# FitzHugh–Nagumo recurrence with attention and FFN: how GpSimd feeds the per-step drive to VectorE

A Trainium2 kernel in raw Bass, reviewed for correctness before it was run.

## The reference

~~~python
import numpy as np
import jax
import jax.numpy as jnp
def _softmax(x, axis=-1):
    return jax.nn.softmax(x, axis=axis)
def _gelu(x):
    return jax.nn.gelu(x, approximate=True)
def _silu(x):
    return jax.nn.silu(x)
def _sigmoid(x):
    return jax.nn.sigmoid(x)
def _layernorm(x, axis=-1, eps=1e-05):
    m = jnp.mean(x, axis=axis, keepdims=True)
    v = jnp.var(x, axis=axis, keepdims=True)
    return (x - m) / jnp.sqrt(v + eps)
def _scatter_add(tgt, idx, src, axis=0):
    return tgt.at[idx].add(src)
def _segment_sum(src, seg, n):
    return jax.ops.segment_sum(src, seg, n)
kernel_name = 'mk_adaln_attn_ffn_d1_seqx_r8_ec3b6a'
def setup_inputs(seed: int=0):
    np.random.seed(seed)
    _w = jnp.asarray
    def _rec_inputs():
        import jax
        import jax.numpy as jnp
        _rk = jax.random.key(seed)
        x = 8.748e-05 + 1 * jax.random.normal(jax.random.fold_in(_rk, 1), (8, 128, 256), jnp.float32)
        _lenS = 128 - jax.random.randint(jax.random.fold_in(_rk, 7), (8,), 0, max(1, 128 // 4) + 1, jnp.int32)
        _lenS2 = 128 - jax.random.randint(jax.random.fold_in(_rk, 8), (8,), 0, max(1, 128 // 4) + 1, jnp.int32)
        cond_2048 = -9.80646e-05 + 1.00041 * jax.random.normal(jax.random.fold_in(_rk, 11), (8, 256), jnp.float32)
        return (x, cond_2048)
    x, cond_2048 = _rec_inputs()
    def _L0_cond_setup():
        import jax, jax.numpy as jnp
        import numpy as np
        DT = 0.01
        EPSILON = 0.08
        ALPHA = 0.7
        BETA = 0.8
        CLAMP = 20.0
        B, T, N = (32, 128, 256)
        def _derivative(q, p, drive, coupling, bias):
            i_couple = jnp.tanh(q) @ coupling.T
            dq = q - q ** 3 / 3.0 - p + drive + i_couple + bias
            dp = EPSILON * (q + ALPHA - BETA * p)
            return (dq, dp)
        def _rk4_step(q, p, drive, coupling, bias):
            dq1, dp1 = _derivative(q, p, drive, coupling, bias)
            dq2, dp2 = _derivative(q + 0.5 * DT * dq1, p + 0.5 * DT * dp1, drive, coupling, bias)
            dq3, dp3 = _derivative(q + 0.5 * DT * dq2, p + 0.5 * DT * dp2, drive, coupling, bias)
            dq4, dp4 = _derivative(q + DT * dq3, p + DT * dp3, drive, coupling, bias)
            q_next = q + DT / 6.0 * (dq1 + 2 * dq2 + 2 * dq3 + dq4)
            p_next = p + DT / 6.0 * (dp1 + 2 * dp2 + 2 * dp3 + dp4)
            q_next = jnp.clip(q_next, -CLAMP, CLAMP)
            p_next = jnp.clip(p_next, -CLAMP, CLAMP)
            return (q_next, p_next)
        key = jax.random.key(seed)
        k1, k2, k3, k4 = jax.random.split(key, 4)
        return {'q0': jax.random.normal(k1, (B, N), dtype=jnp.float32), 'p0': jax.random.normal(k2, (B, N), dtype=jnp.float32), 'input_drive_seq': jax.random.normal(k3, (B, T, N), dtype=jnp.float32), 'coupling': jax.random.normal(k4, (N, N), dtype=jnp.float32) * 0.01, 'bias': jnp.zeros((N,), dtype=jnp.float32)}
    _L0_cond_all = _L0_cond_setup()
    _L0_cond_in = {k: v for k, v in _L0_cond_all.items() if k in ('coupling', 'bias')}
    del _L0_cond_all
    def _L0_attn_setup():
        import jax, jax.numpy as jnp
        import numpy as np
        HIDDEN = 256
        KEY = 256
        EPS = 1e-05
        key = jax.random.key(seed)
        k1, k2, k3 = jax.random.split(key, 3)
        B, S = (4, 256)
        x = jax.random.normal(k1, (B, S, HIDDEN), dtype=jnp.float32)
        bq = 1.0 / np.sqrt(HIDDEN)
        qkv = jax.random.uniform(k2, (HIDDEN, KEY * 3), minval=-bq, maxval=bq, dtype=jnp.float32)
        bo = 1.0 / np.sqrt(KEY)
        o_proj = jax.random.uniform(k3, (KEY, HIDDEN), minval=-bo, maxval=bo, dtype=jnp.float32)
        gamma = jnp.ones((HIDDEN,), dtype=jnp.float32)
        beta = jnp.zeros((HIDDEN,), dtype=jnp.float32)
        return {'x': x, 'qkv': qkv, 'o_proj': o_proj, 'gamma': gamma, 'beta': beta}
    _L0_attn_all = _L0_attn_setup()
    _L0_attn_in = {k: v for k, v in _L0_attn_all.items() if k in ('qkv', 'o_proj', 'gamma', 'beta')}
    del _L0_attn_all
    def _L0_cond2_setup():
        import math
        import jax, jax.numpy as jnp
        import numpy as np
        ENCODER_SIZE = 128
        NUM_HEADER = 16
        DK = ENCODER_SIZE // NUM_HEADER
        B, S = (4, 256)
        key = jax.random.key(seed)
        kx, km, kq, kk, kv, ko = jax.random.split(key, 6)
        x = jax.random.normal(kx, (B, ENCODER_SIZE, S), dtype=jnp.float32)
        mask = (jax.random.uniform(km, (B, S)) < 0.9).astype(jnp.float32)
        lim = math.sqrt(6.0 / (ENCODER_SIZE + DK))
        Wq = jax.random.uniform(kq, (NUM_HEADER, ENCODER_SIZE, DK), minval=-lim, maxval=lim, dtype=jnp.float32)
        Wk = jax.random.uniform(kk, (NUM_HEADER, ENCODER_SIZE, DK), minval=-lim, maxval=lim, dtype=jnp.float32)
        Wv = jax.random.uniform(kv, (NUM_HEADER, ENCODER_SIZE, DK), minval=-lim, maxval=lim, dtype=jnp.float32)
        limo = math.sqrt(6.0 / ENCODER_SIZE)
        Wo = jax.random.uniform(ko, (ENCODER_SIZE, ENCODER_SIZE), minval=-limo, maxval=limo, dtype=jnp.float32)
        return {'x': x, 'mask': mask, 'Wq': Wq, 'Wk': Wk, 'Wv': Wv, 'Wo': Wo}
    _L0_cond2_all = _L0_cond2_setup()
    _L0_cond2_in = {k: v for k, v in _L0_cond2_all.items() if k in ('Wq', 'Wk', 'Wv', 'Wo')}
    del _L0_cond2_all
    def _L0_ffn_setup():
        import jax, jax.numpy as jnp
        import numpy as np
        HIDDEN = 256
        INTER = 1024
        BATCH, LOCAL_SEQ = (2, 512)
        key = jax.random.key(seed)
        k1, k2, k3 = jax.random.split(key, 3)
        h_shard = jax.random.normal(k1, (BATCH, LOCAL_SEQ, HIDDEN), dtype=jnp.float32)
        w_gate_up = jax.random.normal(k2, (2 * INTER, HIDDEN), dtype=jnp.float32) * 0.02
        w_down = jax.random.normal(k3, (HIDDEN, INTER), dtype=jnp.float32) * 0.02
        return {'h_shard': h_shard, 'w_gate_up': w_gate_up, 'w_down': w_down}
    _L0_ffn_all = _L0_ffn_setup()
    _L0_ffn_in = {k: v for k, v in _L0_ffn_all.items() if k in ('w_gate_up', 'w_down')}
    del _L0_ffn_all
    return {'x': x, 'cond_2048': cond_2048, 'L0_cond_coupling': _L0_cond_in['coupling'], 'L0_cond_bias': _L0_cond_in['bias'], 'L0_attn_qkv': _L0_attn_in['qkv'], 'L0_attn_o_proj': _L0_attn_in['o_proj'], 'L0_attn_gamma': _L0_attn_in['gamma'], 'L0_attn_beta': _L0_attn_in['beta'], 'L0_cond2_Wq': _L0_cond2_in['Wq'], 'L0_cond2_Wk': _L0_cond2_in['Wk'], 'L0_cond2_Wv': _L0_cond2_in['Wv'], 'L0_cond2_Wo': _L0_cond2_in['Wo'], 'L0_ffn_w_gate_up': _L0_ffn_in['w_gate_up'], 'L0_ffn_w_down': _L0_ffn_in['w_down']}
def reference(x, cond_2048, L0_cond_coupling, L0_cond_bias, L0_attn_qkv, L0_attn_o_proj, L0_attn_gamma, L0_attn_beta, L0_cond2_Wq, L0_cond2_Wk, L0_cond2_Wv, L0_cond2_Wo, L0_ffn_w_gate_up, L0_ffn_w_down):
    import jax
    import jax.numpy as jnp
    def _L0_cond_ref(q0, p0, input_drive_seq, coupling, bias):
        import jax, jax.numpy as jnp
        import numpy as np
        DT = 0.01
        EPSILON = 0.08
        ALPHA = 0.7
        BETA = 0.8
        CLAMP = 20.0
        B, T, N = (32, 128, 256)
        def _derivative(q, p, drive, coupling, bias):
            i_couple = jnp.tanh(q) @ coupling.T
            dq = q - q ** 3 / 3.0 - p + drive + i_couple + bias
            dp = EPSILON * (q + ALPHA - BETA * p)
            return (dq, dp)
        def _rk4_step(q, p, drive, coupling, bias):
            dq1, dp1 = _derivative(q, p, drive, coupling, bias)
            dq2, dp2 = _derivative(q + 0.5 * DT * dq1, p + 0.5 * DT * dp1, drive, coupling, bias)
            dq3, dp3 = _derivative(q + 0.5 * DT * dq2, p + 0.5 * DT * dp2, drive, coupling, bias)
            dq4, dp4 = _derivative(q + DT * dq3, p + DT * dp3, drive, coupling, bias)
            q_next = q + DT / 6.0 * (dq1 + 2 * dq2 + 2 * dq3 + dq4)
            p_next = p + DT / 6.0 * (dp1 + 2 * dp2 + 2 * dp3 + dp4)
            q_next = jnp.clip(q_next, -CLAMP, CLAMP)
            p_next = jnp.clip(p_next, -CLAMP, CLAMP)
            return (q_next, p_next)
        drive_tbn = jnp.swapaxes(input_drive_seq, 0, 1)
        def scan_fn(carry, drive):
            q, p = carry
            q, p = _rk4_step(q, p, drive, coupling, bias)
            return ((q, p), q)
        (_, _), q_trace_tbn = jax.lax.scan(scan_fn, (q0, p0), drive_tbn)
        return jnp.swapaxes(q_trace_tbn, 0, 1)
    def _L0_attn_ref(x, qkv, o_proj, gamma, beta):
        import jax, jax.numpy as jnp
        import numpy as np
        HIDDEN = 256
        KEY = 256
        EPS = 1e-05
        residual = x
        mu = jnp.mean(x, axis=-1, keepdims=True)
        var = jnp.mean((x - mu) ** 2, axis=-1, keepdims=True)
        x_norm = (x - mu) / jnp.sqrt(var + EPS) * gamma + beta
        q = x_norm @ qkv[:, :KEY]
        k = x_norm @ qkv[:, KEY:2 * KEY]
        v = x_norm @ qkv[:, 2 * KEY:]
        scale = 1.0 / jnp.sqrt(jnp.float32(KEY))
        scores = jnp.einsum('bsk,btk->bst', q, k) * scale
        S_len = x.shape[1]
        causal = jnp.tril(jnp.ones((S_len, S_len), dtype=bool))
        scores = jnp.where(causal[None], scores, -jnp.inf)
        attn = jax.nn.softmax(scores, axis=-1)
        out = attn @ v
        out = out @ o_proj
        return out + residual
    def _L0_cond2_ref(x, mask, Wq, Wk, Wv, Wo):
        import math
        import jax, jax.numpy as jnp
        import numpy as np
        ENCODER_SIZE = 128
        NUM_HEADER = 16
        DK = ENCODER_SIZE // NUM_HEADER
        B, S = (4, 256)
        num_header = Wq.shape[0]
        dk = Wq.shape[2]
        sqrt_dk_inv = 1.0 / math.sqrt(dk)
        xt = jnp.transpose(x, (0, 2, 1))
        q = xt @ Wq[1]
        k = xt @ Wk[1]
        v = xt @ Wv[1]
        scores = jnp.einsum('bqd,bkd->bqk', q, k) * sqrt_dk_inv
        hmask = mask[:, None, :]
        vmask = mask[:, :, None]
        scores = scores * hmask + (1.0 - hmask) * -1e+30
        attn = jax.nn.softmax(scores, axis=2) * vmask
        head = attn @ v
        heads = jnp.tile(head, (1, 1, num_header))
        out = heads @ Wo
        return jnp.transpose(out, (0, 2, 1))
    def _L0_ffn_ref(h_shard, w_gate_up, w_down):
        import jax, jax.numpy as jnp
        import numpy as np
        HIDDEN = 256
        INTER = 1024
        BATCH, LOCAL_SEQ = (2, 512)
        batch, local_seq, hidden = h_shard.shape
        gate_up = jnp.einsum('bsh,oh->bso', h_shard, w_gate_up)
        gate, up = jnp.split(gate_up, 2, axis=-1)
        h = jax.nn.silu(gate) * up
        out = jnp.einsum('bsi,hi->bsh', h, w_down)
        return out
    x = x + _L0_attn_ref(_L0_cond_ref(cond_2048, cond_2048, x, L0_cond_coupling, L0_cond_bias), L0_attn_qkv, L0_attn_o_proj, L0_attn_gamma, L0_attn_beta)
    x = x + _L0_ffn_ref(_L0_cond2_ref(x, cond_2048, L0_cond2_Wq, L0_cond2_Wk, L0_cond2_Wv, L0_cond2_Wo), L0_ffn_w_gate_up, L0_ffn_w_down)
    return x
_drawn_inputs = setup_inputs
def setup_inputs(seed=0):
    import zlib
    import numpy as np
    out = dict(_drawn_inputs(seed))
    spreads = {'L0_cond_bias': (0.0, 0.1), 'L0_attn_gamma': (1.0, 0.2), 'L0_attn_beta': (0.0, 0.316)}
    factors = {}
    for name, (base, spread) in spreads.items():
        noise = np.random.default_rng([zlib.crc32(name.encode()), seed]).standard_normal(out[name].shape)
        drawn = base * np.exp(spread * noise) if base else spread * noise
        out[name] = jnp.asarray(drawn.astype(out[name].dtype))
    for name, factor in factors.items():
        out[name] = (out[name] * factor).astype(out[name].dtype)
    return out
~~~

## The kernel before

This version failed with a data race:

~~~text
RaceCondition: Single-core race (core 0)
WRITE(drive_now) without proper synchronization with prior op READ(drive_now) which is DVE instruction #59, but this WRITE is only synchronized with DVE instructions through #58.
Prior Instruction I-350 : DVE TensorScalarPtr wait:S[p_ready0]>=R[DVE_tmp_347] out=[dt.float32@gp_set:[[16, 128], [1, 16]]] in=[dt.float32@p1_set:[[16, 128], [1, 16]], -0.005, dt.float32@drive_now_set:[[16, 128], [1, 16]]] op0=AluOpType.mult reverse0=False op1=AluOpType.add reverse1=False apply_transpose=False is_tensor_scalar_addr=False is_scalar_tensor_tensor=True is_tensor_tensor_scan=False negate_second_output=False  update:S[gp_ready]++1
Current Instruction I-129 :  PL TensorCopy out=[dt.float32@drive_now_set:[[16, 128], [1, 16]]] in=[dt.float32@drive_set:R[Pool_tmp_134][[2048, 128], [1, 16]]]  update:S[drive_fed]++1
~~~

~~~python
from contextlib import ExitStack
import concourse.bass as bass
from concourse import mybir
P = 128
B, T, N = 8, 128, 256
NC = N // P
COLS = NC * B
TOK = B * T
HALF = 512
INTER = 1024
NJ = INTER // P
HEADS, DK = 16, 8
DT = 0.01
EPS_P = 0.08
ALPHA, BETA, CLAMP = 0.7, 0.8, 20.0
P_SHIFT = ALPHA / BETA
E2 = 0.5 * DT * EPS_P
LN_EPS = 1e-5
NEG = -1e30
MASKED = -3e38
STEP = [0.5 * DT, 0.5 * DT, DT, DT / 6.0]
LINEAR = [0.5 * DT, 0.5 * DT, DT, 1.0 / 3.0 + DT / 6.0]
CUBIC = [0.5 * DT / 3.0, 0.5 * DT / 3.0, DT / 3.0, DT / 18.0]
ALU = mybir.AluOpType
ACT = mybir.ActivationFunctionType
F32 = mybir.dt.float32
F16 = mybir.dt.float16
U32 = mybir.dt.uint32
AX_X = mybir.AxisListType.X
EXPONENT = 0x7F800000
def fhn_attention_ffn(nc, x_feat, x_tok, cond_feat, cond_row, coupling_t, bias, wq_t, wk_t, wv_t,
                      wo, gamma, beta, wq2_t, wk2_t, wv2_t, wo2, w_gate_up_t, w_down_t, out):
    with ExitStack() as ctx:
        def sb(name, shape, dt=F32):
            return ctx.enter_context(nc.sbuf_tensor(name, shape, dt))
        def sem(name):
            return ctx.enter_context(nc.semaphore(name))
        psum = ctx.enter_context(nc.psum_tensor("psum", [P, 8, HALF], F32))
        hid = sb("hid", [P, NJ, TOK])
        shared = hid[:, :, :].rearrange("p (a h) n -> p a (h n)", h=2)
        xf = shared[:, 0, :].rearrange("p (t c) -> p t c", c=COLS)
        qtok = shared[:, 1, :].rearrange("p (b n) -> p b n", b=B)
        xn = shared[:, 2, :].rearrange("p (b n) -> p b n", b=B)
        z = shared[:, 3, :].rearrange("p (c n) -> p c n", c=NC)
        xt = sb("xt", [P, B, N])
        cf = sb("cf", [P, COLS])
        ct = sb("ct", [P, NC, N])
        bias_sb = sb("bias_sb", [P, NC])
        wqt = sb("wqt", [P, NC, N])
        wkt = sb("wkt", [P, NC, N])
        wvt = sb("wvt", [P, NC, N])
        wo_sb = sb("wo_sb", [P, NC, N])
        gam = sb("gam", [P, NC])
        bet = sb("bet", [P, NC])
        hm = sb("hm", [P, B, N])
        wq2 = sb("wq2", [DK, P])
        wk2 = sb("wk2", [DK, P])
        wv2 = sb("wv2", [P, P])
        wo2_sb = sb("wo2_sb", [P, P])
        wgu = sb("wgu", [P, NC, 2 * INTER])
        wd = sb("wd", [P, NJ, N])
        ident = sb("ident", [P, P])
        causal = sb("causal", [P, T])
        cmax = sb("cmax", [P, 1])
        call = sb("call", [P, 1])
        cclip = sb("cclip", [P, 1])
        cexp = sb("cexp", [P, 1])
        cinv = sb("cinv", [P, 1])
        cscaled = sb("cscaled", [P, NC, N])
        c_hi = sb("c_hi", [P, NC, N], F16)
        c_lo = sb("c_lo", [P, NC, N], F16)
        gain = sb("gain", [P, 4])
        bias_d = sb("bias_d", [P, NC])
        drive = sb("drive", [P, T, COLS])
        q = sb("q", [P, 4, COLS])
        qc = sb("qc", [P, COLS])
        p1 = sb("p1", [P, COLS])
        pu = sb("pu", [P, COLS])
        ps_ = sb("ps_", [P, COLS])
        p2 = sb("p2", [P, COLS])
        p3 = sb("p3", [P, COLS])
        p4 = sb("p4", [P, COLS])
        y = sb("y", [P, 4, COLS])
        g = sb("g", [P, 4, COLS])
        bq = sb("bq", [P, COLS])
        gp = sb("gp", [P, COLS])
        w = sb("w", [P, 4, COLS])
        drive_now = sb("drive_now", [P, COLS])
        r3 = sb("r3", [P, COLS])
        v1 = sb("v1", [P, COLS])
        v2 = sb("v2", [P, COLS])
        v3 = sb("v3", [P, COLS])
        s1 = sb("s1", [P, COLS])
        s2 = sb("s2", [P, COLS])
        u = sb("u", [P, 4, COLS])
        base = sb("base", [P, 4, COLS])
        th = psum[:, 2, 0:COLS]
        th_hi = sb("th_hi", [P, COLS], F16)
        th_lo = sb("th_lo", [P, COLS], F16)
        trace = sb("trace", [P, T, COLS])
        wqk = sb("wqk", [P, NC, N])
        wvo = sb("wvo", [P, NC, N])
        resid = sb("resid", [P, B, N])
        stats = sb("stats", [P, B, 6])
        mv = sb("mv", [P, B, 2])
        vare = sb("vare", [P, B])
        std = sb("std", [P, B])
        rstd = sb("rstd", [P, B])
        xnt = sb("xnt", [P, NC, TOK])
        vo = sb("vo", [P, B, N])
        sm = sb("sm", [P, B, T])
        nmax = sb("nmax", [P, B])
        ex = sb("ex", [P, B, T])
        rsum = sb("rsum", [P, B])
        rinv = sb("rinv", [P, B])
        ext = sb("ext", [P, B, T])
        x1 = sb("x1", [P, B, N])
        a2 = sb("a2", [P, P])
        wvo2 = sb("wvo2", [P, P])
        km = sb("km", [P, B, N])
        x1h = sb("x1h", [P, B, N])
        z2 = sb("z2", [P, B, N])
        vo2 = sb("vo2", [P, B, NC, P])
        sm2 = sb("sm2", [P, 2, NC, N])
        max2 = sb("max2", [P, B, NC])
        nmax2 = sb("nmax2", [P, B, NC])
        ex2 = sb("ex2", [P, 2, NC, N])
        sum2 = sb("sum2", [P, B, NC])
        inv2 = sb("inv2", [P, B, NC])
        r2 = sb("r2", [P, B, NC])
        ext2 = sb("ext2", [P, 2, NC, N])
        ht = xnt
        sg = sb("sg", [P, 2, HALF])
        yout = xt
        ct_in = sem("ct_in")
        cond_in = sem("cond_in")
        bias_in = sem("bias_in")
        xf_in = sem("xf_in")
        attn_in = sem("attn_in")
        xt_in = sem("xt_in")
        hm_in = sem("hm_in")
        w2_in = sem("w2_in")
        ffn_in = sem("ffn_in")
        zeroed = sem("zeroed")
        consts = sem("consts")
        cmax_done = sem("cmax_done")
        call_done = sem("call_done")
        cprep = sem("cprep")
        c_split = sem("c_split")
        bias_done = sem("bias_done")
        drive_done = sem("drive_done")
        gain_done = sem("gain_done")
        q_ready = [sem(f"q_ready{s}") for s in range(4)]
        clip_ready = sem("clip_ready")
        pu_ready = sem("pu_ready")
        hi_ready = [sem(f"hi_ready{s}") for s in range(4)]
        tanh_ready = [sem(f"tanh_ready{s}") for s in range(4)]
        lo_ready = [sem(f"lo_ready{s}") for s in range(4)]
        coupled = [sem(f"coupled{s}") for s in range(4)]
        w_ready = [sem(f"w_ready{s}") for s in range(4)]
        u_ready = [sem(f"u_ready{s}") for s in range(4)]
        base_ready = [sem(f"base_ready{s}") for s in range(4)]
        p_ready = [sem(f"p_ready{s}") for s in range(4)]
        gp_ready = sem("gp_ready")
        s_ready = sem("s_ready")
        bq_ready = sem("bq_ready")
        drive_fed = sem("drive_fed")
        saved = sem("saved")
        folded = sem("folded")
        folded_out = sem("folded_out")
        km_done = sem("km_done")
        tq_ready = sem("tq_ready")
        tq_copied = sem("tq_copied")
        resid_done = sem("resid_done")
        stats_done = sem("stats_done")
        mv_done = sem("mv_done")
        var_done = sem("var_done")
        std_done = sem("std_done")
        rstd_done = sem("rstd_done")
        xn_done = sem("xn_done")
        xnt_psum = sem("xnt_psum")
        xnt_dve = sem("xnt_dve")
        xnt_act = sem("xnt_act")
        z_psum = sem("z_psum")
        z_dve = sem("z_dve")
        z_act = sem("z_act")
        vo_psum = sem("vo_psum")
        vo_dve = sem("vo_dve")
        vo_act = sem("vo_act")
        s_psum = sem("s_psum")
        sm_done = sem("sm_done")
        nmax_done = sem("nmax_done")
        ex_done = sem("ex_done")
        rinv_done = sem("rinv_done")
        ext_psum = sem("ext_psum")
        ext_dve = sem("ext_dve")
        ext_act = sem("ext_act")
        o_psum = sem("o_psum")
        x1_done = sem("x1_done")
        x1h_done = sem("x1h_done")
        z2_psum = sem("z2_psum")
        z2_dve = sem("z2_dve")
        z2_act = sem("z2_act")
        vo2_psum = sem("vo2_psum")
        vo2_dve = sem("vo2_dve")
        vo2_act = sem("vo2_act")
        s2_psum = sem("s2_psum")
        sm2_done = sem("sm2_done")
        nmax2_done = sem("nmax2_done")
        ex2_done = sem("ex2_done")
        inv2_done = sem("inv2_done")
        r2_done = sem("r2_done")
        ext2_psum = sem("ext2_psum")
        ext2_done = sem("ext2_done")
        h_psum = sem("h_psum")
        h_done = sem("h_done")
        gu_psum = sem("gu_psum")
        silu_done = sem("silu_done")
        hid_done = sem("hid_done")
        y_psum = sem("y_psum")
        y_done = sem("y_done")
        out_done = sem("out_done")
        block = ctx.enter_context(nc.Block())
        @block.sync
        def _(sp):
            sp.dma_start(ct[:, :, :], coupling_t).then_inc(ct_in, 16)
            sp.dma_start(cf[:, :], cond_feat).then_inc(cond_in, 16)
            sp.dma_start(bias_sb[:, :], bias).then_inc(bias_in, 16)
            sp.dma_start(xf[:, :, :], x_feat).then_inc(xf_in, 16)
            for dst, src in ((wqt, wq_t), (wkt, wk_t), (wvt, wv_t), (wo_sb, wo)):
                sp.dma_start(dst[:, :, :], src).then_inc(attn_in, 16)
            for dst, src in ((gam, gamma), (bet, beta)):
                sp.dma_start(dst[:, :], src).then_inc(attn_in, 16)
            sp.dma_start(wq2[:, :], wq2_t).then_inc(w2_in, 16)
            sp.dma_start(wk2[:, :], wk2_t).then_inc(w2_in, 16)
            sp.dma_start(wo2_sb[:, :], wo2).then_inc(w2_in, 16)
            for h in range(HEADS):
                sp.dma_start(wv2[h * DK:(h + 1) * DK, :], wv2_t).then_inc(w2_in, 16)
            sp.dma_start(hm[:, :, :].rearrange("p b n -> p (b n)"),
                         cond_row.partition_broadcast(P)).then_inc(hm_in, 16)
            sp.dma_start(xt[:, :, :], x_tok).then_inc(xt_in, 16)
            sp.dma_start(wgu[:, :, :], w_gate_up_t).then_inc(ffn_in, 16)
            sp.dma_start(wd[:, :, :], w_down_t).then_inc(ffn_in, 16)
            for b in range(B):
                sp.wait_ge(y_done, b + 1)
                sp.dma_start(out[b, :, :], yout[:, b, :]).then_inc(out_done, 16)
            sp.wait_ge(out_done, 16 * B)
        @block.gpsimd
        def _(pool):
            nc.gpsimd.memset(ident[:, :], 0.0).then_inc(zeroed, 1)
            nc.gpsimd.memset(causal[:, :], 0.0).then_inc(zeroed, 1)
            pool.wait_ge(cmax_done, 1)
            nc.gpsimd.partition_all_reduce(call[:, :], cmax[:, :], P,
                                           bass.bass_isa.ReduceOp.max).then_inc(call_done, 1)
            pool.wait_ge(zeroed, 2)
            nc.gpsimd.affine_select(out=ident[:, :], in_=ident[:, :], compare_op=ALU.not_equal, fill=1.0,
                                    base=0, pattern=[[-1, P]], channel_multiplier=1).then_inc(consts, 1)
            nc.gpsimd.affine_select(out=causal[:, :], in_=causal[:, :], compare_op=ALU.is_ge, fill=MASKED,
                                    base=0, pattern=[[-1, T]], channel_multiplier=1).then_inc(consts, 1)
            pool.wait_ge(hm_in, 16)
            nc.gpsimd.tensor_scalar(km[:, :, :], hm[:, :, :], -1.0, 1.0, ALU.mult, ALU.add).then_inc(km_done, 1)
            pool.wait_ge(km_done, 1)
            nc.gpsimd.tensor_scalar(km[:, :, :], km[:, :, :], NEG, 1.0, ALU.mult, ALU.mult).then_inc(km_done, 1)
            pool.sem_inc(saved, 1)
            pool.wait_ge(drive_done, 2)
            with pool.Fori(0, T) as t:
                pool.wait_ge(bq_ready, t + 1)
                nc.gpsimd.tensor_copy(drive_now[:, :], drive[:, bass.ds(t, 1), :].rearrange("p a c -> p (a c)"))\
                    .then_inc(drive_fed, 1)
                pool.wait_ge(clip_ready, t + 2)
                nc.gpsimd.tensor_copy(trace[:, bass.ds(t, 1), :].rearrange("p a c -> p (a c)"),
                                      qc[:, :]).then_inc(saved, 1)
            pool.wait_ge(xt_in, 16)
            for i in range(4):
                pool.wait_ge(tq_copied, i + 1)
                nc.gpsimd.tensor_tensor(resid[:, 2 * i:2 * i + 2, :], xt[:, 2 * i:2 * i + 2, :],
                                        qtok[:, 2 * i:2 * i + 2, :], ALU.add).then_inc(resid_done, 1)
        @block.scalar
        def _(act):
            act.wait_ge(xf_in, 16)
            act.wait_ge(bias_done, 2)
            for c in range(NC):
                nc.scalar.activation(drive[:, 0:T, c * B:(c + 1) * B], xf[:, :, c * B:(c + 1) * B],
                                     ACT.Identity, bias=bias_d[:, c:c + 1],
                                     scale=0.5 * DT).then_inc(drive_done, 1)
            with act.Fori(0, T) as t:
                for s in range(4):
                    act.wait_ge(q_ready[s], t + 1)
                    nc.scalar.activation(th_hi[:, :], q[:, s, :], ACT.Tanh).then_inc(hi_ready[s], 1)
                    nc.scalar.activation(th, q[:, s, :], ACT.Tanh).then_inc(tanh_ready[s], 1)
            for i in range(4):
                act.wait_ge(tq_ready, i + 1)
                nc.scalar.activation(qtok[:, 2 * i:2 * i + 2, :].rearrange("p a n -> p (a n)"),
                                     psum[:, i, :], ACT.Copy).then_inc(tq_copied, 1)
            act.wait_ge(var_done, 1)
            nc.scalar.activation(std[:, :], vare[:, :], ACT.Sqrt).then_inc(std_done, 1)
            act.wait_ge(attn_in, 16 * 6)
            for i in range(2):
                act.wait_ge(xnt_psum, i + 1)
                nc.scalar.activation(xnt[:, 1, i * HALF:(i + 1) * HALF], psum[:, 6 + i, :], ACT.Identity,
                                     bias=bet[:, 1:2], scale=gam[:, 1:2]).then_inc(xnt_act, 1)
            for i in range(2):
                act.wait_ge(z_psum, 2 * i + 2)
                nc.scalar.activation(z[:, 1, i * HALF:(i + 1) * HALF], psum[:, 2 + i, :],
                                     ACT.Copy).then_inc(z_act, 1)
            for i in range(2):
                act.wait_ge(vo_psum, 2 * i + 2)
                nc.scalar.activation(vo[:, 4 * i + 2:4 * i + 4, :].rearrange("p a n -> p (a n)"),
                                     psum[:, 5 + 2 * i, :], ACT.Copy).then_inc(vo_act, 1)
            for b in range(B):
                act.wait_ge(nmax_done, b // 4 + 1)
                nc.scalar.activation(ex[:, b, :], sm[:, b, :], ACT.Exp, bias=nmax[:, b:b + 1],
                                     accum_out=rsum[:, b:b + 1]).then_inc(ex_done, 1)
            act.wait_ge(ext_psum, 2)
            nc.scalar.activation(ext[:, 4:8, :].rearrange("p a n -> p (a n)"), psum[:, 3, :],
                                 ACT.Copy).then_inc(ext_act, 1)
            for i in range(4):
                act.wait_ge(z2_psum, i + 1)
                nc.scalar.activation(z2[:, 2 * i:2 * i + 2, :].rearrange("p a n -> p (a n)"),
                                     psum[:, i, :], ACT.Copy).then_inc(z2_act, 1)
            for i in range(4):
                act.wait_ge(vo2_psum, i + 1)
                nc.scalar.activation(vo2[:, 2 * i:2 * i + 2, :, :].rearrange("p a c n -> p (a c n)"),
                                     psum[:, 4 + i, :], ACT.Copy).then_inc(vo2_act, 1)
            for b in range(B):
                act.wait_ge(nmax2_done, b + 1)
                if b >= 2:
                    act.wait_ge(ext2_psum, b - 1)
                for c in range(NC):
                    nc.scalar.activation(ex2[:, b % 2, c, :], sm2[:, b % 2, c, :], ACT.Exp,
                                         bias=nmax2[:, b, c:c + 1],
                                         accum_out=sum2[:, b, c:c + 1]).then_inc(ex2_done, 1)
            for n in range(2 * NJ):
                act.wait_ge(gu_psum, n + 1)
                if n >= 2:
                    act.wait_ge(hid_done, n - 1)
                nc.scalar.activation(sg[:, n % 2, :], psum[:, 4 + 2 * (n % 2), :], ACT.Silu).then_inc(silu_done, 1)
        @block.vector
        def _(dve):
            stt = nc.vector.scalar_tensor_tensor
            dve.wait_ge(ct_in, 16)
            nc.vector.reduce_max(cmax[:, :], ct[:, :, :].rearrange("p c n -> p (c n)"), AX_X,
                                 apply_absolute_value=True).then_inc(cmax_done, 1)
            dve.wait_ge(bias_in, 16)
            nc.vector.tensor_scalar(bias_d[:, :], bias_sb[:, :], -P_SHIFT, 0.5 * DT, ALU.add,
                                    ALU.mult).then_inc(bias_done, 2)
            dve.wait_ge(call_done, 1)
            nc.vector.tensor_scalar(cclip[:, :], call[:, :], 2.0 ** -100, None, ALU.max).then_inc(cprep, 1)
            dve.wait_ge(cprep, 1)
            nc.vector.tensor_scalar(cexp[:, :].bitcast(U32), cclip[:, :].bitcast(U32), EXPONENT, None,
                                    ALU.bitwise_and).then_inc(cprep, 1)
            nc.vector.tensor_scalar(cinv[:, :].bitcast(U32), cclip[:, :].bitcast(U32), EXPONENT, EXPONENT,
                                    ALU.bitwise_and, ALU.bitwise_xor).then_inc(cprep, 1)
            dve.wait_ge(cprep, 3)
            nc.vector.tensor_scalar(cscaled[:, :, :], ct[:, :, :], cinv[:, 0:1], 2.0 ** 12, ALU.mult,
                                    ALU.mult).then_inc(cprep, 1)
            for s in range(4):
                last = nc.vector.tensor_scalar(gain[:, s:s + 1], cexp[:, :], STEP[s] * 2.0 ** -13, None, ALU.mult)
                last.then_inc(gain_done, 1)
            dve.wait_ge(cprep, 4)
            nc.vector.tensor_copy(c_hi[:, :, :], cscaled[:, :, :]).then_inc(cprep, 1)
            dve.wait_ge(cprep, 5)
            nc.vector.tensor_tensor(c_lo[:, :, :], cscaled[:, :, :], c_hi[:, :, :],
                                    ALU.subtract).then_inc(c_split, 1)
            dve.wait_ge(cond_in, 16)
            nc.vector.tensor_scalar(p1[:, :], cf[:, :], -P_SHIFT, None, ALU.add).then_inc(p_ready[0], 1)
            nc.vector.tensor_copy(qc[:, :], cf[:, :]).then_inc(clip_ready, 1)
            dve.sem_inc(pu_ready, 1)
            nc.vector.tensor_copy(q[:, 0, :], cf[:, :]).then_inc(q_ready[0], 1)
            dve.sem_inc(bq_ready, 1)
            dve.wait_ge(gain_done, 4)
            dve.wait_ge(drive_fed, 1)
            def axpy(dst, a, scalar, b, op1=ALU.add):
                return stt(out=dst, in0=a, scalar=scalar, in1=b, op0=ALU.mult, op1=op1)
            def square(s, qs):
                return stt(out=w[:, s, :], in0=qs, scalar=CUBIC[s], in1=qs, op0=ALU.mult,
                           op1=ALU.mult).then_inc(w_ready[s], 1)
            def cubic(s, qs, t):
                dve.wait_ge(w_ready[s], t + 1)
                stt(out=u[:, s, :], in0=w[:, s, :], scalar=LINEAR[s], in1=qs, op0=ALU.subtract,
                    op1=ALU.mult).then_inc(u_ready[s], 1)
            def split_tanh(s, t):
                dve.wait_ge(tanh_ready[s], t + 1)
                nc.vector.tensor_tensor(th_lo[:, :], th, th_hi[:, :], ALU.subtract).then_inc(lo_ready[s], 1)
            def sum_base(s, t):
                dve.wait_ge(u_ready[s], t + 1)
                axpy(base[:, s, :], g[:, s, :], 1.0 / 3.0 if s == 3 else 1.0, u[:, s, :],
                     ALU.subtract).then_inc(base_ready[s], 1)
            def add_coupling(s, t):
                dve.wait_ge(coupled[s], t + 1)
                stt(out=q[:, (s + 1) % 4, :].rearrange("p (c b) -> p c b", c=NC), in0=psum[:, 0:NC, 0:B],
                    scalar=gain[:, s:s + 1], in1=base[:, s, :].rearrange("p (c b) -> p c b", c=NC),
                    op0=ALU.mult, op1=ALU.add).then_inc(q_ready[(s + 1) % 4], 1)
            def stage_one_inputs(t):
                dve.wait_ge(p_ready[0], t + 1)
                axpy(gp[:, :], p1[:, :], -0.5 * DT, drive_now[:, :]).then_inc(gp_ready, 1)
                dve.wait_ge(clip_ready, t + 1)
                square(0, qc[:, :])
                dve.wait_ge(gp_ready, t + 1)
                nc.vector.tensor_tensor(g[:, 0, :], gp[:, :], qc[:, :], ALU.add)
            with dve.Fori(0, T) as t:
                stage_one_inputs(t)
                split_tanh(0, t)
                cubic(0, qc[:, :], t)
                axpy(y[:, 0, :], p1[:, :], -BETA, qc[:, :])
                sum_base(0, t)
                dve.wait_ge(base_ready[0], t + 1)
                nc.vector.tensor_tensor(bq[:, :], qc[:, :], drive_now[:, :], ALU.add).then_inc(bq_ready, 1)
                add_coupling(0, t)
                axpy(p2[:, :], y[:, 0, :], E2, p1[:, :])
                dve.wait_ge(q_ready[1], t + 1)
                square(1, q[:, 1, :])
                axpy(g[:, 1, :], y[:, 0, :], -0.5 * DT * E2, g[:, 0, :])
                axpy(v1[:, :], qc[:, :], -2.0, bq[:, :])
                cubic(1, q[:, 1, :], t)
                split_tanh(1, t)
                axpy(y[:, 1, :], p2[:, :], -BETA, q[:, 1, :])
                sum_base(1, t)
                axpy(r3[:, :], bq[:, :], 2.0, qc[:, :], ALU.subtract)
                dve.wait_ge(base_ready[1], t + 1)
                nc.vector.tensor_tensor(v2[:, :], v1[:, :], q[:, 1, :], ALU.add)
                add_coupling(1, t)
                axpy(p3[:, :], y[:, 1, :], E2, p1[:, :]).then_inc(p_ready[2], 1)
                dve.wait_ge(q_ready[2], t + 1)
                square(2, q[:, 2, :])
                axpy(s1[:, :], y[:, 1, :], 2.0, y[:, 0, :])
                dve.wait_ge(p_ready[2], t + 1)
                axpy(g[:, 2, :], p3[:, :], -DT, r3[:, :])
                cubic(2, q[:, 2, :], t)
                split_tanh(2, t)
                axpy(y[:, 2, :], p3[:, :], -BETA, q[:, 2, :])
                sum_base(2, t)
                dve.wait_ge(base_ready[2], t + 1)
                axpy(v3[:, :], q[:, 2, :], 2.0, v2[:, :])
                add_coupling(2, t)
                axpy(s2[:, :], y[:, 2, :], 2.0, s1[:, :]).then_inc(s_ready, 1)
                axpy(p4[:, :], y[:, 2, :], 2.0 * E2, p1[:, :]).then_inc(p_ready[3], 1)
                dve.wait_ge(q_ready[3], t + 1)
                square(3, q[:, 3, :])
                dve.wait_ge(s_ready, t + 1)
                axpy(ps_[:, :], s2[:, :], DT * EPS_P / 6.0, p1[:, :])
                dve.wait_ge(p_ready[3], t + 1)
                axpy(g[:, 3, :], p4[:, :], -0.5 * DT, v3[:, :])
                cubic(3, q[:, 3, :], t)
                split_tanh(3, t)
                dve.wait_ge(saved, t + 1)
                axpy(y[:, 3, :], p4[:, :], -BETA, q[:, 3, :])
                sum_base(3, t)
                dve.wait_ge(base_ready[3], t + 1)
                axpy(pu[:, :], y[:, 3, :], DT * EPS_P / 6.0, ps_[:, :]).then_inc(pu_ready, 1)
                add_coupling(3, t)
                dve.wait_ge(pu_ready, t + 2)
                nc.vector.tensor_scalar(p1[:, :], pu[:, :], -CLAMP - P_SHIFT, CLAMP - P_SHIFT, ALU.max,
                                        ALU.min).then_inc(p_ready[0], 1)
                dve.wait_ge(q_ready[0], t + 2)
                nc.vector.tensor_scalar(qc[:, :], q[:, 0, :], -CLAMP, CLAMP, ALU.max,
                                        ALU.min).then_inc(clip_ready, 1)
            dve.wait_ge(folded, 1)
            nc.vector.tensor_copy(wqk[:, :, :].rearrange("p c n -> p (c n)"), psum[:, 4, :]).then_inc(folded_out, 1)
            nc.vector.tensor_copy(wvo[:, :, :].rearrange("p c n -> p (c n)"), psum[:, 5, :]).then_inc(folded_out, 1)
            nc.vector.tensor_scalar(a2[:, :], psum[:, 6, 0:P], DK ** -0.5, None, ALU.mult)
            nc.vector.tensor_copy(wvo2[:, :], psum[:, 6, P:2 * P]).then_inc(folded_out, 1)
            for b in range(B):
                dve.wait_ge(tq_copied, b // 2 + 1)
                nc.vector.bn_stats(stats[:, b, :], qtok[:, b, :]).then_inc(stats_done, 1)
            for b in range(B):
                dve.wait_ge(stats_done, b + 1)
                nc.vector.bn_aggr(mv[:, b, :], stats[:, b, :]).then_inc(mv_done, 1)
            dve.wait_ge(mv_done, B)
            nc.vector.tensor_scalar(vare[:, :], mv[:, :, 1], LN_EPS, None, ALU.add).then_inc(var_done, 1)
            dve.wait_ge(std_done, 1)
            nc.vector.reciprocal(rstd[:, :], std[:, :]).then_inc(rstd_done, 1)
            dve.wait_ge(rstd_done, 1)
            for b in range(B):
                nc.vector.tensor_scalar(xn[:, b, :], qtok[:, b, :], mv[:, b, 0:1], rstd[:, b:b + 1],
                                        ALU.subtract, ALU.mult).then_inc(xn_done, 1)
            dve.wait_ge(attn_in, 16 * 6)
            for i in range(2):
                dve.wait_ge(xnt_psum, i + 1)
                nc.vector.tensor_scalar(xnt[:, 0, i * HALF:(i + 1) * HALF], psum[:, 4 + i, :], gam[:, 0:1],
                                        bet[:, 0:1], ALU.mult, ALU.add).then_inc(xnt_dve, 1)
            for i in range(2):
                dve.wait_ge(z_psum, 2 * i + 1)
                nc.vector.tensor_copy(z[:, 0, i * HALF:(i + 1) * HALF], psum[:, i, :]).then_inc(z_dve, 1)
            for i in range(2):
                dve.wait_ge(vo_psum, 2 * i + 1)
                nc.vector.tensor_copy(vo[:, 4 * i:4 * i + 2, :].rearrange("p a n -> p (a n)"),
                                      psum[:, 4 + 2 * i, :]).then_inc(vo_dve, 1)
            dve.wait_ge(consts, 2)
            for i in range(2):
                dve.wait_ge(s_psum, i + 1)
                stt(out=sm[:, 4 * i:4 * i + 4, :], in0=psum[:, i, :].rearrange("p (a n) -> p a n", a=4),
                    scalar=float(N) ** -0.5, in1=causal[:, None, :].to_broadcast([P, 4, T]), op0=ALU.mult,
                    op1=ALU.add).then_inc(sm_done, 1)
                dve.wait_ge(sm_done, i + 1)
                nc.vector.tensor_reduce(nmax[:, 4 * i:4 * i + 4], sm[:, 4 * i:4 * i + 4, :], AX_X, ALU.max,
                                        negate=True).then_inc(nmax_done, 1)
            dve.wait_ge(ex_done, B)
            nc.vector.reciprocal(rinv[:, :], rsum[:, :]).then_inc(rinv_done, 1)
            dve.wait_ge(ext_psum, 1)
            nc.vector.tensor_copy(ext[:, 0:4, :].rearrange("p a n -> p (a n)"), psum[:, 2, :]).then_inc(ext_dve, 1)
            dve.wait_ge(rinv_done, 1)
            dve.wait_ge(resid_done, 4)
            for b in range(B):
                dve.wait_ge(o_psum, b // 2 + 1)
                stt(out=x1[:, b, :], in0=psum[:, 4 + b // 2, (b % 2) * N:(b % 2 + 1) * N], scalar=rinv[:, b:b + 1],
                    in1=resid[:, b, :], op0=ALU.mult, op1=ALU.add).then_inc(x1_done, 1)
            dve.wait_ge(hm_in, 16)
            for b in range(B):
                dve.wait_ge(x1_done, b + 1)
                nc.vector.tensor_tensor(x1h[:, b, :], x1[:, b, :], hm[:, b, :], ALU.mult).then_inc(x1h_done, 1)
            dve.wait_ge(km_done, 2)
            def masked_max(b):
                dve.wait_ge(s2_psum, b + 1)
                if b >= 2:
                    dve.wait_ge(ex2_done, 2 * (b - 1))
                for c in range(NC):
                    nc.vector.tensor_tensor_reduce(out=sm2[:, b % 2, c, :], in0=psum[:, b % 2, c * N:(c + 1) * N],
                                                   in1=km[:, b, :], scale=1.0, scalar=MASKED, op0=ALU.add,
                                                   op1=ALU.max, accum_out=max2[:, b, c:c + 1]).then_inc(sm2_done, 1)
                dve.wait_ge(sm2_done, 2 * (b + 1))
                nc.vector.tensor_scalar(nmax2[:, b, :], max2[:, b, :], -1.0, None, ALU.mult).then_inc(nmax2_done, 1)
            def turned(b):
                dve.wait_ge(ext2_psum, b + 1)
                nc.vector.tensor_copy(ext2[:, b % 2, :, :].rearrange("p c n -> p (c n)"),
                                      psum[:, 2, :]).then_inc(ext2_done, 1)
                nc.vector.reciprocal(inv2[:, b, :], sum2[:, b, :]).then_inc(inv2_done, 1)
                dve.wait_ge(inv2_done, b + 1)
                nc.vector.tensor_tensor(r2[:, b, :], inv2[:, b, :],
                                        cf[:, :].rearrange("p (c b) -> p b c", c=NC)[:, b, :],
                                        ALU.mult).then_inc(r2_done, 1)
            def weighed(b):
                dve.wait_ge(h_psum, b + 1)
                dve.wait_ge(r2_done, b + 1)
                nc.vector.tensor_tensor(ht[:, :, b * P:(b + 1) * P],
                                        psum[:, 3, 0:2 * P].rearrange("p (c e) -> p c e", c=NC),
                                        r2[:, b, :, None].to_broadcast([P, NC, P]), ALU.mult).then_inc(h_done, 1)
            def gated(n):
                dve.wait_ge(silu_done, n + 1)
                j, half = n % NJ, n // NJ
                nc.vector.tensor_tensor(hid[:, j, half * HALF:(half + 1) * HALF], sg[:, n % 2, :],
                                        psum[:, 5 + 2 * (n % 2), :], ALU.mult).then_inc(hid_done, 1)
            def finish(b):
                dve.wait_ge(y_psum, b // 2 + 1)
                nc.vector.tensor_tensor(yout[:, b, :], psum[:, b // 2, (b % 2) * N:(b % 2 + 1) * N],
                                        x1[:, b, :], ALU.add).then_inc(y_done, 1)
            masked_max(0)
            masked_max(1)
            for b in range(B):
                turned(b)
                if b + 2 < B:
                    masked_max(b + 2)
                weighed(b)
            for half in range(2):
                for j in range(NJ):
                    gated(half * NJ + j)
                for b in range(4 * half, 4 * half + 4):
                    finish(b)
        @block.tensor
        def _(pe):
            mm = nc.tensor.matmul
            pe.wait_ge(c_split, 1)
            def couple(m, part, th_part, start, stop):
                for k in range(NC):
                    last = mm(psum[:, m, 0:B], part[:, k, m * P:(m + 1) * P], th_part[:, k * B:(k + 1) * B],
                              start=(start and k == 0), stop=(stop and k == NC - 1))
                return last
            with pe.Fori(0, T) as t:
                for s in range(4):
                    pe.wait_ge(hi_ready[s], t + 1)
                    for m in range(NC):
                        couple(m, c_hi, th_hi, True, False)
                        couple(m, c_lo, th_hi, False, False)
                    pe.wait_ge(lo_ready[s], t + 1)
                    for m in range(NC):
                        last = couple(m, c_hi, th_lo, False, True)
                    last.then_inc(coupled[s], 1)
            pe.wait_ge(consts, 1)
            pe.wait_ge(saved, T + 1)
            pe.wait_ge(q_ready[0], T + 1)
            for b in range(B):
                for c in range(NC):
                    last = nc.tensor.transpose(psum[:, b // 2, (b % 2) * N + c * P:(b % 2) * N + (c + 1) * P],
                                               trace[:, :, c * B + b], ident[:, :])
                if b % 2:
                    last.then_inc(tq_ready, 1)
            pe.wait_ge(attn_in, 16 * 6)
            for i, (left, right) in enumerate(((wqt, wkt), (wvt, wo_sb))):
                for m in range(NC):
                    for k in range(NC):
                        last = mm(psum[:, 4 + i, m * N:(m + 1) * N], left[:, k, m * P:(m + 1) * P], right[:, k, :],
                                  start=(k == 0), stop=(k == NC - 1))
            pe.wait_ge(w2_in, 16 * (3 + HEADS))
            mm(psum[:, 6, 0:P], wq2[:, :], wk2[:, :], start=True, stop=True)
            mm(psum[:, 6, P:2 * P], wv2[:, :], wo2_sb[:, :], start=True, stop=True).then_inc(folded, 1)
            pe.wait_ge(folded_out, 3)
            for b in range(B):
                pe.wait_ge(xn_done, b + 1)
                for c in range(NC):
                    last = nc.tensor.transpose(psum[:, 4 + 2 * c + b // 4, (b % 4) * P:(b % 4 + 1) * P],
                                               xn[:, b, c * P:(c + 1) * P], ident[:, :])
                if b % 4 == 3:
                    last.then_inc(xnt_psum, 1)
            pe.wait_ge(tq_copied, 4)
            for i in range(2):
                pe.wait_ge(xnt_dve, i + 1)
                pe.wait_ge(xnt_act, i + 1)
                for m in range(NC):
                    for k in range(NC):
                        last = mm(psum[:, 2 * m + i, :], wqk[:, k, m * P:(m + 1) * P],
                                  xnt[:, k, i * HALF:(i + 1) * HALF], start=(k == 0), stop=(k == NC - 1))
                    last.then_inc(z_psum, 1)
            for b in range(B):
                for k in range(NC):
                    last = mm(psum[:, 4 + b // 2, (b % 2) * N:(b % 2 + 1) * N], xnt[:, k, b * P:(b + 1) * P],
                              wvo[:, k, :], start=(k == 0), stop=(k == NC - 1))
                if b % 2:
                    last.then_inc(vo_psum, 1)
            pe.wait_ge(z_dve, 2)
            pe.wait_ge(z_act, 2)
            for b in range(B):
                for k in range(NC):
                    last = mm(psum[:, b // 4, (b % 4) * T:(b % 4 + 1) * T], z[:, k, b * P:(b + 1) * P],
                              xnt[:, k, b * P:(b + 1) * P], start=(k == 0), stop=(k == NC - 1))
                if b % 4 == 3:
                    last.then_inc(s_psum, 1)
            for b in range(B):
                pe.wait_ge(ex_done, b + 1)
                last = nc.tensor.transpose(psum[:, 2 + b // 4, (b % 4) * T:(b % 4 + 1) * T], ex[:, b, :], ident[:, :])
                if b % 4 == 3:
                    last.then_inc(ext_psum, 1)
            pe.wait_ge(vo_dve, 2)
            pe.wait_ge(vo_act, 2)
            for b in range(B):
                if b % 4 == 0:
                    pe.wait_ge((ext_dve, ext_act)[b // 4], 1)
                last = mm(psum[:, 4 + b // 2, (b % 2) * N:(b % 2 + 1) * N], ext[:, b, :], vo[:, b, :],
                          start=True, stop=True)
                if b % 2:
                    last.then_inc(o_psum, 1)
            pe.wait_ge(sm_done, 2)
            for i in range(4):
                pe.wait_ge(x1_done, 2 * i + 2)
                mm(psum[:, i, :], a2[:, :], x1[:, 2 * i:2 * i + 2, :].rearrange("p a n -> p (a n)"),
                   start=True, stop=True).then_inc(z2_psum, 1)
            pe.wait_ge(x1_done, B)
            for b in range(B):
                for c in range(NC):
                    last = mm(psum[:, 4 + b // 2, (b % 2) * N + c * P:(b % 2) * N + (c + 1) * P],
                              x1[:, b, c * P:(c + 1) * P], wvo2[:, :], start=True, stop=True)
                if b % 2:
                    last.then_inc(vo2_psum, 1)
            def scores2(b):
                if b == 0:
                    pe.wait_ge(z2_act, 4)
                else:
                    pe.wait_ge(sm2_done, max(2 * (b - 1), 0))
                pe.wait_ge(x1h_done, b + 1)
                for c in range(NC):
                    last = mm(psum[:, b % 2, c * N:(c + 1) * N], z2[:, b, c * P:(c + 1) * P], x1h[:, b, :],
                              start=True, stop=True)
                last.then_inc(s2_psum, 1)
            def turn2(b):
                pe.wait_ge(ex2_done, 2 * b + 2)
                if b >= 1:
                    pe.wait_ge(ext2_done, b)
                for c in range(NC):
                    for k in range(NC):
                        last = nc.tensor.transpose(psum[:, 2, k * N + c * P:k * N + (c + 1) * P],
                                                   ex2[:, b % 2, c, k * P:(k + 1) * P], ident[:, :])
                last.then_inc(ext2_psum, 1)
            def weigh2(b):
                pe.wait_ge(ext2_done, b + 1)
                if b == 0:
                    pe.wait_ge(vo2_act, 4)
                else:
                    pe.wait_ge(h_done, b)
                for c in range(NC):
                    for k in range(NC):
                        last = mm(psum[:, 3, c * P:(c + 1) * P], ext2[:, b % 2, k, c * P:(c + 1) * P],
                                  vo2[:, b, k, :], start=(k == 0), stop=(k == NC - 1))
                last.then_inc(h_psum, 1)
            scores2(0)
            scores2(1)
            for b in range(B):
                turn2(b)
                if b + 2 < B:
                    scores2(b + 2)
                weigh2(b)
            pe.wait_ge(ffn_in, 32)
            pe.wait_ge(h_done, B)
            for half in range(2):
                for j in range(NJ):
                    n = half * NJ + j
                    if n >= 2:
                        pe.wait_ge(hid_done, n - 1)
                    for gu in range(2):
                        for k in range(NC):
                            last = mm(psum[:, 4 + 2 * (n % 2) + gu, :],
                                      wgu[:, k, gu * INTER + j * P:gu * INTER + (j + 1) * P],
                                      ht[:, k, half * HALF:(half + 1) * HALF],
                                      start=(k == 0), stop=(k == NC - 1))
                    last.then_inc(gu_psum, 1)
                pe.wait_ge(hid_done, NJ * (half + 1))
                for b in range(4 * half, 4 * half + 4):
                    for j in range(NJ):
                        last = mm(psum[:, b // 2, (b % 2) * N:(b % 2 + 1) * N], hid[:, j, b * P:(b + 1) * P],
                                  wd[:, j, :], start=(j == 0), stop=(j == NJ - 1))
                    if b % 2:
                        last.then_inc(y_psum, 1)
def kernel(x, cond_2048, L0_cond_coupling, L0_cond_bias, L0_attn_qkv, L0_attn_o_proj, L0_attn_gamma,
           L0_attn_beta, L0_cond2_Wq, L0_cond2_Wk, L0_cond2_Wv, L0_cond2_Wo, L0_ffn_w_gate_up, L0_ffn_w_down):
    import numpy as np
    import concourse.bacc as bacc
    from concourse.bass_utils import run_bass_kernel_spmd
    def chunks(a):
        a = np.asarray(a)
        a = a.reshape(a.shape[0] // P, P, *a.shape[1:])
        return np.ascontiguousarray(np.moveaxis(a, 0, 1))
    x = np.asarray(x)
    cond = np.asarray(cond_2048)
    qkv = np.asarray(L0_attn_qkv)
    arrays = {
        "x_feat": np.ascontiguousarray(x.reshape(B, T, NC, P).transpose(3, 1, 2, 0).reshape(P, T, COLS)),
        "x_tok": np.ascontiguousarray(x.transpose(1, 0, 2)),
        "cond_feat": np.ascontiguousarray(cond.reshape(B, NC, P).transpose(2, 1, 0).reshape(P, COLS)),
        "cond_row": np.ascontiguousarray(cond.reshape(B * N)),
        "coupling_t": chunks(np.asarray(L0_cond_coupling).T),
        "bias": chunks(L0_cond_bias),
        "wq_t": chunks(qkv[:, 0:N].T),
        "wk_t": chunks(qkv[:, N:2 * N].T),
        "wv_t": chunks(qkv[:, 2 * N:3 * N].T),
        "wo": chunks(L0_attn_o_proj),
        "gamma": chunks(L0_attn_gamma),
        "beta": chunks(L0_attn_beta),
        "wq2_t": np.ascontiguousarray(np.asarray(L0_cond2_Wq)[1].T),
        "wk2_t": np.ascontiguousarray(np.asarray(L0_cond2_Wk)[1].T),
        "wv2_t": np.ascontiguousarray(np.asarray(L0_cond2_Wv)[1].T),
        "wo2": np.ascontiguousarray(np.asarray(L0_cond2_Wo)),
        "w_gate_up_t": chunks(np.asarray(L0_ffn_w_gate_up).T),
        "w_down_t": chunks(np.asarray(L0_ffn_w_down).T),
    }
    nc = bacc.Bacc("TRN2", target_bir_lowering=False, num_devices=1)
    args = [nc.dram_tensor(f"in_{k}", a.shape, mybir.dt.from_np(a.dtype), kind="ExternalInput").ap()
            for k, a in arrays.items()]
    out = nc.dram_tensor("out_y", (B, T, N), F32, kind="ExternalOutput").ap()
    fhn_attention_ffn(nc, *args, out)
    result = run_bass_kernel_spmd(nc, [{f"in_{k}": a for k, a in arrays.items()}], core_ids=[0])
    return result.results[0]["out_y"]
~~~

## The change

GpSimd copies one time step of the precomputed `drive` into the fixed buffer `drive_now`, so that VectorE reads it at a static address in every trip. The copy now runs one step ahead. Step 0 is loaded before the loop, and trip t loads step t + 1 once `bq`, the last reader of step t, has finished. VectorE waits for the new step in the middle of its trip, and a zeroed extra row in `drive` gives the last trip something to copy.

~~~diff
--- before.py
+++ after.py
@@ -70,9 +70,9 @@
         c_hi = sb("c_hi", [P, NC, N], F16)
         c_lo = sb("c_lo", [P, NC, N], F16)
         gain = sb("gain", [P, 4])
         bias_d = sb("bias_d", [P, NC])
-        drive = sb("drive", [P, T, COLS])
+        drive = sb("drive", [P, T + 1, COLS])
         q = sb("q", [P, 4, COLS])
         qc = sb("qc", [P, COLS])
         p1 = sb("p1", [P, COLS])
         pu = sb("pu", [P, COLS])
@@ -261,12 +261,14 @@
             nc.gpsimd.tensor_scalar(km[:, :, :], hm[:, :, :], -1.0, 1.0, ALU.mult, ALU.add).then_inc(km_done, 1)
             pool.wait_ge(km_done, 1)
             nc.gpsimd.tensor_scalar(km[:, :, :], km[:, :, :], NEG, 1.0, ALU.mult, ALU.mult).then_inc(km_done, 1)
             pool.sem_inc(saved, 1)
-            pool.wait_ge(drive_done, 2)
+            nc.gpsimd.memset(drive[:, T, :], 0.0).then_inc(drive_done, 1)
+            pool.wait_ge(drive_done, 3)
+            nc.gpsimd.tensor_copy(drive_now[:, :], drive[:, 0, :]).then_inc(drive_fed, 1)
             with pool.Fori(0, T) as t:
                 pool.wait_ge(bq_ready, t + 1)
-                nc.gpsimd.tensor_copy(drive_now[:, :], drive[:, bass.ds(t, 1), :].rearrange("p a c -> p (a c)"))\
+                nc.gpsimd.tensor_copy(drive_now[:, :], drive[:, bass.ds(t + 1, 1), :].rearrange("p a c -> p (a c)"))\
                     .then_inc(drive_fed, 1)
                 pool.wait_ge(clip_ready, t + 2)
                 nc.gpsimd.tensor_copy(trace[:, bass.ds(t, 1), :].rearrange("p a c -> p (a c)"),
                                       qc[:, :]).then_inc(saved, 1)
@@ -366,9 +368,8 @@
             nc.vector.tensor_scalar(p1[:, :], cf[:, :], -P_SHIFT, None, ALU.add).then_inc(p_ready[0], 1)
             nc.vector.tensor_copy(qc[:, :], cf[:, :]).then_inc(clip_ready, 1)
             dve.sem_inc(pu_ready, 1)
             nc.vector.tensor_copy(q[:, 0, :], cf[:, :]).then_inc(q_ready[0], 1)
-            dve.sem_inc(bq_ready, 1)
             dve.wait_ge(gain_done, 4)
             dve.wait_ge(drive_fed, 1)
             def axpy(dst, a, scalar, b, op1=ALU.add):
                 return stt(out=dst, in0=a, scalar=scalar, in1=b, op0=ALU.mult, op1=op1)
@@ -427,8 +428,9 @@
                 dve.wait_ge(p_ready[2], t + 1)
                 axpy(g[:, 2, :], p3[:, :], -DT, r3[:, :])
                 cubic(2, q[:, 2, :], t)
                 split_tanh(2, t)
+                dve.wait_ge(drive_fed, t + 2)
                 axpy(y[:, 2, :], p3[:, :], -BETA, q[:, 2, :])
                 sum_base(2, t)
                 dve.wait_ge(base_ready[2], t + 1)
                 axpy(v3[:, :], q[:, 2, :], 2.0, v2[:, :])
~~~

## The check

The check is the build for the chip, then a run in the instruction-level simulator with its race detector on. The run must end, and the outputs must be finite and agree with the reference within bounds. The ways it can end:

A. it passes
B. a data race: two accesses to the same memory (SBUF, PSUM or DRAM) that nothing orders, a PSUM bank conflict among them
C. a semaphore race: a wait that different increments can meet, or an increment or clear that is not ordered with a wait and can change what the wait sees
D. deadlock or hang: instructions wait on each other for ever, whether the build finds the cycle, the simulator stops, or the run times out
E. NaN or inf turns up in an output or on the way
F. wrong values: finite, but they differ from the reference by more than the check allows
G. a read of memory that was never written or still holds another tile's data, or an access out of bounds
H. the build refuses the kernel: no space, an operand or instruction that the hardware rules do not allow, or a check of the builder such as low-precision accumulation
I. the chip stops the program with an error

## The review, before the run

**`drive_now`, the buffer that raced.** Pool is the only writer. VectorE reads it twice per trip: `axpy(gp[:, :], p1[:, :], -0.5 * DT, drive_now[:, :])` and the `bq` add.
- The reported read, DVE #59, is the first instruction of trip 1. About 15 instructions precede the loop and 43 make up a trip. The old loop had no wait on `drive_fed`, so trip 1 could read before Pool wrote.
- Write after read: Pool trip t waits `bq_ready >= t + 1`. The initial `sem_inc` is gone, so only `bq` of trips 0..t can reach that count. `gp` precedes `bq` on VectorE, so both reads of step t are covered.
- Read after write: Pool has raised `drive_fed` to t + 2 after trip t (1 before the loop, then one per trip). VectorE waits `dve.wait_ge(drive_fed, t + 2)` in trip t, ahead of `gp` in trip t + 1. The first trip is covered by `dve.wait_ge(drive_fed, 1)`.
- Values: step 0 before the loop and `bass.ds(t + 1, 1)` inside give trip t the row t.

**Deadlock.** In VectorE trip t, `bq` comes before the new wait, so Pool's copy can start. Pool enters trip t after `clip_ready >= t + 1`, which is raised at the end of VectorE trip t - 1. `saved >= t + 1` needs only Pool trip t - 1. No cycle.

**`drive_done`.** It now has two sources: two ACT increments and one Pool memset. The only wait is for 3, the total, so no subset can satisfy it. This counter is the place that deserves the least trust, because two engines raise it in no fixed order.

**The extra row.** The memset writes `drive[:, T, :]`, offsets 2048 to 2063. ACT writes `0:T`, offsets up to 2047, so the two do not overlap. The last copy reads row T = 128 of 129. It is initialised, and its result is never used.

**Space.** The tensors sum to about 210,440 bytes per partition, of which the change adds 64. The Trainium skill's SBUF page gives about 208 KiB (212,992) usable. It fits with modest padding.

**Cross-trip hazards that the earlier stop left untested.**
- `th_hi` and `th` are rewritten by ACT after `q_ready`. `add_coupling` raises it only after `coupled[s]` and after the subtract in `split_tanh`.
- `th_lo` is rewritten after the previous stage's `coupled` wait.
- PSUM banks 0 and 1 are restarted by PE only along `q_ready` → ACT → `hi_ready`.
- `qc` is overwritten after `saved >= t + 1`, and Pool reads it after `clip_ready >= t + 2`.
- The VectorE skill page says DRAIN does not protect a same-engine read after write. Each such pair here has a wait covering its writer: `y` by `base_ready`, `p2` by `w_ready[1]`, `p3` and `p4` by `p_ready`, `s2` by `s_ready`.

**After the loop.**
- `saved` and `q_ready[0]` both reach T + 1 = 129, as PE expects.
- `folded_out` reaches 3; the untracked `a2` precedes the third increment.
- `z_psum` and `vo_psum` parity matches the banks read.
- `sm2`, `ex2`, `ext2` and `sg` are double-buffered with waits two uses back.
- `hid` overwrites `qtok`, `xn` and `z` only after their readers have signalled.
- `hid_done` waits n - 1 and 8 * (half + 1) match the increments.

**Numerics.** The stage algebra reproduces RK4: `v3` becomes 2q3 + q2 - q + drive, and dividing by 3 gives the right weights. The `p` shift and clip limits agree. `cinv` is 2/`cexp`, so `cscaled` stays below 16384 and fits fp16. The ±1e30 mask terms stay finite after the maximum is subtracted.

**Remaining doubt.** `t + 1` as a slice start is a new expression form, though waits already use it. Phases after the loop were checked only by reading.

A 86%, B 5%, C 3%, D 1%, E 0.5%, F 2%, G 0.5%, H 1.5%, I 0.5%

Forecast: A

## The result

The version passed the check.

## Why

The run with the old handshake decides what had been wrong. VectorE issues 15 instructions before its loop and 43 in each trip, so #58 is the closing `qc` clip of trip 0 and #59 is the `gp` read of trip 1.

In that version the seeded `bq_ready` let Pool trip 0 through at once. Pool then waited `clip_ready >= 2`, raised by #58, and wrote `drive_now` for trip 1. Nothing ordered that write with #59, and the report says just that: "this WRITE is only synchronized with DVE instructions through #58". The report lists the read as the prior operation, so trip 1 read before the row meant for it was written.

The new handshake closes both directions.

- **Write after read.** Pool trip t waits `pool.wait_ge(bq_ready, t + 1)`. Without the seed, that count needs the `bq` add of VectorE trip t, which is the last reader of row t, with `gp` before it. Had the seed stayed, Pool trip 0 would have written row 1 while VectorE trip 0 could still be reading row 0.
- **Read after write.** `dve.wait_ge(drive_fed, t + 2)` stands in VectorE trip t. `drive_fed` holds 1 from the copy before the loop plus one for each Pool trip, so t + 2 means the copy of trip t is done. A wait for t + 1 would ask only for the copy before that one, and `gp` of trip t + 1 would again read unordered.
- **Write after write.** Pool's copy in trip t follows `bq` of trip t, which follows a VectorE wait for the previous copy. The two copies are therefore ordered through VectorE.
- **No cycle.** In VectorE's code `bq` stands before the new wait in the same trip. Inside the loop, Pool's copy waits for that `bq` and, from trip 1 on, comes after the `clip_ready` wait of the trip before. Had the wait been placed above `bq`, VectorE would have waited for a copy that itself waits for `bq`.
- **`drive_done`.** ACT adds two and Pool's memset adds one, and the only wait is for 3, the total. Had the wait stayed at 2, the memset and one ACT instruction could have met it, and Pool's copy of row 0 could have read columns that the other had not yet written.
- **Last trip.** `bass.ds(t + 1, 1)` reaches row 128. The allocation `[P, T + 1, COLS]` has that row, and `nc.gpsimd.memset(drive[:, T, :], 0.0)` fills it. With T rows the copy would have gone past the tensor. Without the memset, and with the wait back at 2, it would have read memory that was never written.

None of these slips was run.

The earlier run stopped in trip 1, so it says nothing about later trips or about the attention and FFN phases. The passing run covers those as a whole, through the race detector and the comparison. It does not show the margin on any single wait, nor the size of the numerical error.

## On a chip

The simulator pass does not show how real engine timing behaves: the Trainium skill's VectorE page warns that a high rate of semaphore increments from one engine can deadlock another on trn2, and the code's recurrence raises semaphores densely from several engines for 128 trips. Accuracy on a chip is likewise not run.

## The review in hindsight

The forecast was right. The deciding step was counting `drive_fed` and `bq_ready` trip by trip in both directions: "Pool has raised `drive_fed` to t + 2 after trip t", together with "The initial `sem_inc` is gone, so only `bq` of trips 0..t can reach that count." The placement argument, that `bq` comes before the new wait, then closed the deadlock question.

Its reading of the old report was right as well. It explained the failure as "trip 1 could read before Pool wrote", and the report lists the read #59 as the prior operation and Pool's write as the current one. The missing `drive_fed` wait that it blamed is that gap, and the change closes it. It did not say what #58 is: its counts of 15 and 43 put #58 at the `qc` clip of trip 0, which raises the `clip_ready` that Pool waited on at the end of its trip 0. Saying so would have matched both numbers in the message.

It ranked `drive_done` as the least trusted place. Its own reason for safety, that the wait is for the total of all increments, was sufficient.

## What to carry to other kernels

When a producer refills a single buffer in a loop, check two handshakes: one from the last reader to the next write, and one from each write to the next read. Write out both counters for the first two trips and the last, including any seed increment, since a seed can let the writer through one trip early. When a copy is moved one step ahead, check the index of the last trip against the allocation, and check that the consumer's signal stands before its new wait. Where two engines raise one semaphore, check that no other mix of their increments can reach the count before the ones that the wait is meant for.
